# A change to a kernel

A Trainium2 kernel in raw Bass. Each change is traced through the code before it is run; then its result is given, and at the end why.

## The inputs

From the reference program:

~~~python
kernel_name = 'mk_gnn_resnorm_d4_gnn_r32_14f152'
~~~

The reference program's inputs, by name, type and shape:

~~~text
x: float32 [3125, 96]
src: int32 [103125]
dst: int32 [103125]
edge_attr_96: float32 [103125, 96]
L0_gnn_W_self: float32 [96, 96]
L0_gnn_W_neigh: float32 [96, 96]
L0_gnn_b: float32 [96]
L1_gnn_Wq: float32 [96, 96]
L1_gnn_bq: float32 [96]
L1_gnn_Wk: float32 [96, 96]
L1_gnn_bk: float32 [96]
L1_gnn_We: float32 [96, 96]
L1_gnn_be: float32 [96]
L1_gnn_Wv: float32 [96, 96]
L1_gnn_bv: float32 [96]
L2_gnn_weight: float32 [96, 96]
L2_gnn_bias: float32 [96]
L3_gnn_W_lin: float32 [96, 96]
L3_gnn_b_lin: float32 [96]
L3_gnn_W_root: float32 [96, 96]
L3_gnn_b_root: float32 [96]
~~~

## The kernel

This version passes the check below. Parts that the changes do not touch are left out, as marked.

~~~python
# ... lines 1 to 8 stand in the diff
    H = 8
    HD = D // H
    NB = x_in.shape[0] // P
    NR = NB * P
    NT = src_in.shape[1]
    G = 5
    CG = 6
    CT = G * CG
    C = NT // CT
    HT = CT // 2
    KV_RING = 3
    USED0 = KV_RING + 1
# ... lines 21 to 27 stand in the diff
            return ctx.enter_context(nc.sbuf_tensor(name, shape, dt))
        def pb(name, shape, dt=fp32):
            return ctx.enter_context(nc.psum_tensor(name, shape, dt))
        def sem(name):
            return ctx.enter_context(nc.semaphore(name))
        kv_tab = nc.dram_tensor("kv_tab", [NR, 2 * D], fp32, kind="Internal").ap()
        q_tab = nc.dram_tensor("q_tab", [NR, 3 * D], bf16, kind="Internal").ap()
        t2_tab = nc.dram_tensor("t2_tab", [NR, D], fp32, kind="Internal").ap()
        t3_tab = nc.dram_tensor("t3_tab", [NR, D], fp32, kind="Internal").ap()
        WA = D + 1
        WT = D + H
        sums = {0: nc.dram_tensor("sum0", [NR, WA], fp32, kind="Internal").ap(),
                1: nc.dram_tensor("sum1", [NR, WT], fp32, kind="Internal").ap(),
                2: nc.dram_tensor("sum2", [NR, WA], fp32, kind="Internal").ap(),
                3: nc.dram_tensor("sum3", [NR, WA], fp32, kind="Internal").ap()}
        tables = {0: x_in, 2: t2_tab, 3: t3_tab}
        def rows(ap):
            return ap.rearrange("(b p) d -> p b d", p=P)
        ident = sb("ident", [P, P])
# ... lines 47 to 57 stand in the diff
        base0 = sb("base0", [P, C])
# ... lines 59 to 61 left out
        span_m = sb("span_m", [1, 1])
# ... lines 63 to 69 stand in the diff
        outdeg = sb("outdeg", [P, NB])
# ... lines 71 to 80 stand in the diff
        w_edge_t = sb("w_edge_t", [D + 1, D])
        w_gcn_t = sb("w_gcn_t", [D + 1, D])
        w_lr_t = sb("w_lr_t", [D + 1, 2 * D])
# ... lines 84 to 106 stand in the diff
        Q_ps = [bank[2], bank[3]]
        T_ps = [bank[4][:, :].bitcast(bf16), bank[5][:, :].bitcast(bf16)]
        acc = bank[6]
        N_t = [bank[0], bank[1]]
        N_o = [bank[2], bank[3]]
        s_in_x, s_in_e, s_in_w, s_zeroed = sem("in_x"), sem("in_e"), sem("in_w"), sem("zeroed")
        s_zeros = sem("zeros_ready")
        s_pool = sem("pool_step")
        s_ident = sem("ident_ready")
        s_identb = sem("identb_ready")
        s_prep = sem("prep_step")
# ... lines 118 to 123 stand in the diff
                n = f"L{k}_"
                self.idx_ready = [sem(n + f"idx_ready{i}") for i in range(2)]
                self.gathered = [sem(n + f"gathered{i}") for i in range(KV_RING)]
                self.used = sem(n + "used")
                self.oh_ready = sem(n + "onehot")
# ... lines 129 to 134 left out
        L = {k: Agg(k) for k in range(4)}
# ... lines 136 to 143 left out
        s_sqrt_in, s_sqrt = sem("sqrt_input"), sem("sqrt_done")
        s_kvq, s_t2, s_t3, s_final = sem("kvq_ready"), sem("t2_ready"), sem("t3_ready"), sem("final_ready")
        s_stored = sem("stored")
        s_waited = sem("waited")
        sums_whole = [sem(f"sums{k}_whole") for k in range(4)]
# ... lines 149 to 156 stand in the diff
        @block.sync
        def _(sp):
            sp.dma_start(dst_all[:, :], dst_in).then_inc(s_in_e, 16)
            sp.dma_start(src_all[:, :], src_in).then_inc(s_in_e, 16)
            sp.dma_start(xa[:, :, :], rows(x_in)).then_inc(s_in_x, 16)
            for t, w in ((w_self_t, w_self), (w_neigh_t, w_neigh), (w_kvq_t, w_kvq), (w_edge_t, w_edge),
                         (w_gcn_t, w_gcn), (w_lr_t, w_lin_root)):
                sp.dma_start(t[:, :], w).then_inc(s_in_w, 16)
# ... lines 165 to 171 stand in the diff
                sp.dma_start(idx[:, h, :], src_in[:, bass.ds(c * CT + h * HT, HT)]).then_inc(a.idx_ready[h], 16)
            def aggregate(k):
                a = L[k]
                with sp.Fori(0, npass) as p:
                    with sp.Fori(0, C) as c:
                        it = sp.snap(p * C + c)
                        for h in range(2):
# ... lines 179 to 184 stand in the diff
                        it = sp.snap(p * C + c)
# ... lines 186 to 189 left out
                        for g in range(CG):
# ... lines 191 to 193 left out
                            sp.dma_start(ea[0:D, g % KV_RING, :],
                                         ea_in[:, bass.ds(c * (CT * P) + g * (G * P), G * P)]
                                         ).then_inc(a.ea_ready[g % KV_RING], 16)
# ... lines 197 to 243 stand in the diff
                        it = pool.snap(p * C + c)
                        for g in range(CG):
                            h = g // (CG // 2)
                            if g % (CG // 2) == 0:
                                pool.wait_ge(a.idx_ready[h], (it + 1) * 16)
                            wait_alone(pool, a.used, it * CG + g + 2)
# ... lines 250 to 256 stand in the diff
                                b = pool.value_load(base_i[0:1, bass.ds(c, 1)], min_val=0, max_val=LAST_BASE)
                                add_window(a, k, w_sum, b, p * (C + 1) + c)
                    b = pool.value_load(base_i[0:1, C:C + 1], min_val=0, max_val=LAST_BASE)
                    add_window(a, k, w_sum, b, p * (C + 1) + C)
# ... lines 261 to 272 stand in the diff
                with act.Fori(0, NB // 2) as i:
                    for u in range(2):
                        n = i * 2 + (u + m * NB)
                        act.wait_ge(n_tr, n + 1)
                        for k, src in enumerate(ins):
                            last = nc.scalar.copy(xs[:, u, k * D:(k + 1) * D],
                                                  src[:, bass.ds(i * 2 + u, 1), 0:D].rearrange("p o d -> p (o d)"))
                        last.then_inc(n_staged, 1)
                    for u in range(2):
                        n = i * 2 + (u + m * NB)
                        act.wait_ge(n_tr, n + 3)
                        act.wait_ge(n_mm, n + 1)
                        w = len(ins) * P
                        nc.scalar.copy(xT[0:D, u, 0:w], N_t[u][0:D, 0:w]).then_inc(n_xT, 1)
            roots = [0]
            def root(ap):
# ... lines 289 to 296 stand in the diff
            with act.Fori(0, npass) as p:
                with act.Fori(0, C) as c:
# ... lines 299 to 302 left out
                    for g in range(CG):
# ... lines 304 to 308 left out
                        nc.scalar.copy(oh[:, u, :, :].rearrange("p g n -> p (g n)"),
                                       oh_b[:, u, :, :].rearrange("p g n -> p (g n)")).then_inc(a.oh32, 1)
                        act.wait_ge(a.sc, n + 1)
                        nc.scalar.activation(msg[:, u, :, D:WT], sc[:, u, :].rearrange("p (g h) -> p g h", h=H),
# ... lines 313 to 321 stand in the diff
            pe.wait_ge(s_ident, 1)
            pe.wait_ge(s_prep, 4)
            for m in range(2):
                last = nc.tensor.transpose(bank[m][0:C, 0:P], cmin[:, m * C:(m + 1) * C], ident[:, :])
            last.then_inc(s_prep_pe, 1)
            pe.wait_ge(s_prep, 8)
# ... lines 328 to 343 stand in the diff
                with pe.Fori(0, npass) as p:
                    with pe.Fori(0, C) as c:
                        it = pe.snap(p * C + c)
                        pe.wait_ge(a.flush_ready, p * (C + 1) + c + 1)
                        for g in range(CG):
                            r = g % KV_RING
# ... lines 350 to 356 stand in the diff
                pe.wait_ge(n_go, m + 1)
                with pe.Fori(0, NB // 2) as i:
                    for u in range(2):
                        n = i * 2 + (u + m * NB)
                        pe.wait_ge(n_staged, n + 1)
                        pe.wait_ge(n_xT, n + 1)
                        for k in range(len(widths)):
                            last = nc.tensor.transpose(N_t[u][0:D, k * P:(k + 1) * P], xs[:, u, k * D:(k + 1) * D],
                                                       ident[:, :])
                        last.then_inc(n_tr, 1)
                    for u in range(2):
                        n = i * 2 + (u + m * NB)
                        pe.wait_ge(n_xT, n + 3)
                        pe.wait_ge(n_ev, n + 1)
                        for k, (w, w_rows) in enumerate(widths):
# ... lines 372 to 378 stand in the diff
            a = A
            def segment(it, g):
# ... lines 381 to 383 left out
                for j in range(G):
                    last = nc.tensor.matmul(acc[:, 0:WT], oh[:, g % 2, j, :], msg[:, g % 2, j, :],
                                            start=(g == 0 and j == 0), stop=(g == CG - 1 and j == G - 1))
                last.then_inc(a.seg, 1)
            with pe.Fori(0, npass) as p:
                with pe.Fori(0, C) as c:
                    it = pe.snap(p * C + c)
                    for g in range(CG):
                        u, r, n = g % 2, g % KV_RING, it * CG + g
# ... lines 393 to 399 stand in the diff
                        pe.wait_ge(a.ohT_sb, n + 1)
                        for j in range(G):
                            last = nc.tensor.transpose(T_ps[u][:, j * P:(j + 1) * P], oh_b[:, u, j, :], ident_b[:, :])
                        last.then_inc(a.ohT_ps, 1)
# ... lines 404 to 410 left out
                        for j in range(G):
                            for part in range(3):
                                last = nc.tensor.matmul(Q_ps[u][:, j * D:(j + 1) * D], ohT[:, u, j, :],
                                                        q_win[:, part * D:(part + 1) * D],
# ... lines 415 to 424 stand in the diff
                def __init__(self, s, base=0):
                    self.s, self.n, self.base = s, 0, base
                def __call__(self, ins):
                    self.n += 1
# ... lines 429 to 441 stand in the diff
            dve.wait_ge(s_in_e, 32)
            prep(V.tensor_copy(dst_f[:, :], dst_all[:, :]))
# ... lines 444 to 456 left out
            prep(V.tensor_tensor(slot0[:, :].rearrange("p (c t) -> p c t", t=CT),
                                 dst_f[:, :].rearrange("p (c t) -> p c t", t=CT),
# ... lines 459 to 489 stand in the diff
                st = Steps(a.step)
                st(V.tensor_copy(slot[:, :], slot0[:, :]))
                st(V.tensor_copy(base_f[:, :], base0[0:1, :]))
# ... lines 493 to 506 stand in the diff
                dve.wait_ge(a.flushed, (p * (C + 1) + c + 1) * 16)
# ... lines 508 to 514 stand in the diff
                        it = dve.snap(p * C + c)
                        for g in range(CG):
                            dve.wait_ge(a.used, it * CG + g + KV_RING)
                            onehot(oh[:, g % 2, :, :], P, slot, c * CT + g * G).then_inc(a.oh_ready, 1)
                        dve.wait_ge(a.used, (it + 1) * CG + USED0)
                        copy_window(a, p, c, it, WA)
                    close_pass(k, p)
            roots = [0]
            def root(ins):
                roots[0] += 1
                ins.then_inc(s_sqrt_in, 1)
                dve.wait_ge(s_sqrt, roots[0])
# ... lines 527 to 536 left out
            def node(m, n_out, evict):
                with dve.Fori(0, NB // 2) as i:
                    for u in range(2):
                        dve.wait_ge(n_mm, i * 2 + (u + m * NB + 3))
                        evict(i * 2 + u, N_o[u]).then_inc(n_ev, 1)
                dve.wait_ge(n_ev, (m + 1) * NB + 2)
# ... lines 543 to 556 stand in the diff
            V.sem_inc(n_go, 1)
# ... lines 558 to 571 stand in the diff
                dve.wait_ge(a.gathered[r], (it * 2 + g // KV_RING + 1) * (16 * G))
                pr = prod[:, u, :].rearrange("p (g d) -> p g d", g=G)
                V.tensor_tensor(pr, kv[:, r, :, 0:D], E_ps[u][:, 0:G * D].rearrange("p (g d) -> p g d", g=G),
                                ALU.mult).then_inc(a.t1, 1)
# ... lines 576 to 585 left out
            def messages(it, g):
# ... lines 587 to 589 left out
                V.tensor_tensor(msg[:, u, :, 0:D].rearrange("p g (h d) -> p g h d", h=H),
                                kv[:, r, :, D:2 * D].rearrange("p g (h d) -> p g h d", h=H), w,
                                ALU.mult).then_inc(a.used, 1)
            def slots(it, c, g):
                n = it * CG + g
# ... lines 595 to 604 stand in the diff
                        if g:
# ... lines 606 to 610 left out
                    dve.wait_ge(a.seg, (it + 1) * CG + 2)
# ... lines 612 to 618 stand in the diff
            for h in range(H):
                st(V.tensor_tensor(agg[:, :, h * HD:(h + 1) * HD], agg[:, :, h * HD:(h + 1) * HD],
                                   agg[:, :, D + h:D + h + 1].broadcast_to([P, NB, HD]), ALU.mult))
            st(V.tensor_tensor(ya[:, :, :], agg[:, :, 0:D], xa[:, :, :], ALU.add))
# ... lines 623 to 639 stand in the diff
            st(V.tensor_tensor(ya[:, :, :], ya[:, :, :], xa[:, :, :], ALU.add))
            layer_norm(ya[:, :, :], xa[:, :, :])
            V.sem_inc(s_final, 1)
def kernel(x, src, dst, edge_attr_96, L0_gnn_W_self, L0_gnn_W_neigh, L0_gnn_b, L1_gnn_Wq, L1_gnn_bq, L1_gnn_Wk, L1_gnn_bk,
# ... lines 644 to 649 left out
    P, NR, NT, E, N = 128, 26 * 128, 810, 103125, 3125
# ... lines 651 to 675 left out
# ... lines 676 to 681 stand in the diff
~~~

## The check

Each version is built for the chip and then run in the instruction-level simulator with its race detector on. The run must end, and the outputs must be finite and agree with the reference within bounds. A version can fail by a data race, a semaphore race, a deadlock, NaN or inf, wrong values, a read of memory that it has not written, or a refusal by the build. The simulator fills memory that was never written with NaN and refuses most reads of bytes that still belong to an earlier tile.

## Change 1, to the kernel above

~~~diff
--- before.py
+++ after.py
@@ -1,8 +1,9 @@
 import concourse.bass as bass
 from concourse import mybir
 from contextlib import ExitStack
-def residual_gnn_kernel(nc, x_in, src_in, dst_in, ea_in, w_self, w_neigh, w_kvq, w_edge, w_gcn, w_lin_root, out):
+def residual_gnn_kernel(nc, x_in, src_in, dst_in, ea_in, w_self, w_neigh, w_kvq, w_edge, w_gcn, w_lin_root, out, n_nodes, n_edges):
     fp32, bf16, i32 = mybir.dt.float32, mybir.dt.bfloat16, mybir.dt.int32
+    fp16, u8 = mybir.dt.float16, mybir.dt.uint8
     ALU, ACT, AX = mybir.AluOpType, mybir.ActivationFunctionType, mybir.AxisListType.X
     P = 128
     D = 96
@@ -21,7 +22,13 @@
     QSCALE = float(HD) ** -0.5
     PAD_DST = 1 << 20
     LAST_BASE = NR - P
-    PASSES_MAX = (3125 - 1) // P + 1
+    PASSES_MAX = (n_nodes - 1) // P + 1
+    NH = (n_nodes + P - 1) // P
+    SW = 16
+    BT = 3
+    BC = NT // BT
+    KEYS = NH * SW
+    ACT_H = 15
     ctx = ExitStack()
     with ctx:
         def sb(name, shape, dt=fp32):
@@ -47,11 +54,22 @@
         ident_b = sb("ident_b", [P, P], bf16)
         iota_i = sb("iota_i", [P, P], i32)
         iota_f = sb("iota_f", [P, P])
+        key_i = sb("key_i", [P, KEYS], i32)
+        iota_h = sb("iota_h", [P, KEYS], fp16)
+        ones = sb("ones", [P, P])
+        zero_b = sb("zero_b", [P, P], bf16)
+        first_f = sb("first_f", [1, BC])
+        first_i = sb("first_i", [1, BC], i32)
+        degsum = sb("degsum", [P, 1])
+        bad_f = sb("bad_f", [1, 1])
+        bad_i = sb("bad_i", [1, 1], i32)
+        outpart = sb("outpart", [P, NH])
         src_all = sb("src_all", [P, NT], i32)
         dst_all = sb("dst_all", [P, NT], i32)
         dst_f = sb("dst_f", [P, NT])
         slot0 = sb("slot0", [P, NT])
         slot = sb("slot", [P, NT])
+        key = slot
         cmin = sb("cmin", [P, 2 * C])
         cred = sb("cred", [C, 2])
         cwide = sb("cwide", [C, 2, P])
@@ -63,7 +81,6 @@
         span_i = sb("span_i", [1, 1], i32)
         xa = sb("xa", [P, NB, D])
         ya = sb("ya", [P, NB, D])
-        za = sb("za", [P, NB, D])
         agg = sb("agg", [P, NB, WT])
         sq = agg[:, :, 0:D]
         stat = sb("stat", [P, 4, NB])
@@ -71,10 +88,23 @@
         indeg = sb("indeg", [P, NB])
         dinv_out = sb("dinv_out", [P, NB])
         dinv_in = sb("dinv_in", [P, NB])
-        kvq = sb("kvq", [P, NB, 3 * D])
-        qs = sb("qs", [P, NB, 3 * D], bf16)
-        r3 = kvq[:, :, D:2 * D]
-        t3 = kvq[:, :, 0:D]
+        parts = sb("parts", [P, NB, 3 * D + 2], bf16)
+        MID, LOW, HIGH, ONE = 0, D, 2 * D, 3 * D
+        counts = sb("counts", [P, NH, NH * P], u8)
+        area = sb("area", [P, NB * 3 * D])
+        kvq = area[:, :].rearrange("p (b d) -> p b d", d=3 * D)
+        at = 0
+        def carve(n):
+            nonlocal at
+            at += n
+            return area[:, at - n:at]
+        kv = carve(KV_RING * G * 2 * D).rearrange("p (r g d) -> p r g d", r=KV_RING, g=G)
+        oh = carve(2 * G * P).rearrange("p (u g n) -> p u g n", u=2, g=G)
+        ea = carve(KV_RING * G * P).rearrange("p (r n) -> p r n", r=KV_RING)
+        prod = carve(2 * G * D).rearrange("p (u n) -> p u n", u=2)
+        r3 = area[:, (KV_RING * 2 * D + 2 * P) * G:][:, 0:NB * D].rearrange("p (b d) -> p b d", d=D)
+        block_b = area[:, 0:NH * P].bitcast(bf16).rearrange("p (u h n) -> p u h n", u=2, h=NH)
+        key_oh = area[:, 0:BT * KEYS].bitcast(bf16).rearrange("p (u t n) -> p u t n", u=2, t=BT)
         w_self_t = sb("w_self_t", [D + 1, D])
         w_neigh_t = sb("w_neigh_t", [D, D])
         w_kvq_t = sb("w_kvq_t", [D + 1, 3 * D])
@@ -84,23 +114,14 @@
         xs = sb("xs", [P, 2, 2 * D])
         xT = sb("xT", [D + 1, 2, 2 * P])
         idx = sb("idx", [P, 2, HT], i32)
-        kv = sb("kv", [P, KV_RING, G, 2 * D])
-        xg = sb("xg", [P, KV_RING, G, WA])
-        ea = sb("ea", [D + 1, KV_RING, G * P])
-        oh = sb("oh", [P, 2, G, P])
         oh_b = sb("oh_b", [P, 2, G, P], bf16)
         ohT = sb("ohT", [P, 2, G, P], bf16)
         q_land = sb("q_land", [P, 3 * D], bf16)
         q_win = sb("q_win", [P, 3 * D], bf16)
-        prod = sb("prod", [P, 2, G * D])
         sc = sb("sc", [P, 2, G * H])
         msg = sb("msg", [P, 2, G, WT])
         flush = sb("flush", [P, WT])
-        zeros = sb("zeros", [P, NB * WT])
-        lo_i = sb("lo_i", [P, NT], i32)
-        hi_i = sb("hi_i", [P, NT], i32)
         lo_f = sb("lo_f", [P, NT])
-        hi_f = sb("hi_f", [P, NT])
         oh_hi = sb("oh_hi", [P, 2, G, NB], bf16)
         bank = [pb(f"bank{i}", [P, 512]) for i in range(8)]
         E_ps = [bank[0], bank[1]]
@@ -118,6 +139,15 @@
         s_prep_pe = sem("prep_transposed")
         s_base = sem("bases_ready")
         s_deg_oh, s_deg_mm = sem("deg_onehot"), sem("deg_summed")
+        b_clear, b_oh, b_mm, b_fix, b_wr = (sem("counts_clear"), sem("window_onehot"), sem("window_summed"),
+                                            sem("window_joined"), sem("window_written"))
+        d_go, d_cv, d_ca, d_mm, d_ea, d_st, d_ev = (sem("dense_parts"), sem("dense_block_dve"), sem("dense_block_act"),
+                                              sem("dense_product"), sem("dense_high_part"), sem("dense_mid_part"), sem("dense_evicted"))
+        s_degsum, s_total, s_bad = sem("degree_sums"), sem("total"), sem("bad_known")
+        s_outdeg = sem("outdeg_step")
+        d_parts = sem("dense_dve_step")
+        deg_step = sem("outdeg_dve_step")
+        s_tab2, s_tab3 = sem("t2_stored"), sem("t3_stored")
         block = ctx.enter_context(nc.Block())
         class Agg:
             def __init__(self, k):
@@ -149,8 +179,11 @@
         sums_loaded = [sem(f"sums{k}_loaded") for k in range(4)]
         def passes(eng):
             eng.wait_ge(s_base, 1)
-            span = eng.value_load(span_i[0:1, 0:1], min_val=0, max_val=3124)
+            span = eng.value_load(span_i[0:1, 0:1], min_val=0, max_val=n_nodes - 1)
             return eng.snap(span // P + 1, min_val=1, max_val=PASSES_MAX)
+        def load_bad(eng):
+            eng.wait_ge(s_bad, 1)
+            return eng.value_load(bad_i[0:1, 0:1], min_val=0, max_val=1)
         def wait_alone(eng, s, value):
             eng.wait_ge(s, value)
             eng.sem_inc(s_waited, 1)
@@ -165,7 +198,8 @@
             sp.wait_ge(s_zeros, 1)
             for k in range(4):
                 w = sums[k].shape[1]
-                sp.dma_start(sums[k].rearrange("(p b) d -> p (b d)", p=P), zeros[:, 0:NB * w]).then_inc(s_zeroed, 16)
+                sp.dma_start(sums[k].rearrange("(p b) d -> p (b d)", p=P),
+                             agg[:, :, :].rearrange("p b d -> p (b d)")[:, 0:NB * w]).then_inc(s_zeroed, 16)
             npass = passes(sp)
             def load_idx(a, it, c, h):
                 sp.wait_ge(a.used, it * CG + h * (CG // 2) + 1)
@@ -179,6 +213,7 @@
                             load_idx(a, it, c, h)
             def attention():
                 a = A
+                sp.wait_ge(a.go, 2)
                 with sp.Fori(0, npass) as p:
                     wait_alone(sp, a.pass_ready, p + 1)
                     with sp.Fori(0, C) as c:
@@ -197,47 +232,52 @@
             def load_sums(k, w):
                 sp.wait_ge(sums_whole[k], 1)
                 sp.dma_start(agg[:, :, 0:w], rows(sums[k])).then_inc(sums_loaded[k], 16)
-            aggregate(0)
-            load_sums(0, WA)
+            bad = load_bad(sp)
+            with sp.If(bad):
+                aggregate(0)
+                load_sums(0, WA)
             sp.wait_ge(s_kvq, 1)
             sp.dma_start(rows(kv_tab), kvq[:, :, 0:2 * D]).then_inc(s_stored, 16)
-            sp.dma_start(rows(q_tab), qs[:, :, :]).then_inc(s_stored, 16)
+            sp.dma_start(rows(q_tab), parts[:, :, 0:3 * D]).then_inc(s_stored, 16)
             sp.wait_ge(s_stored, 32)
             sp.sem_inc(L[1].go, 1)
             attention()
             load_sums(1, WT)
-            sp.wait_ge(s_t2, 1)
-            sp.dma_start(rows(t2_tab), ya[:, :, :]).then_inc(s_stored, 16)
-            sp.wait_ge(s_stored, 48)
-            sp.sem_inc(L[2].go, 1)
-            aggregate(2)
-            load_sums(2, WA)
-            sp.wait_ge(s_t3, 1)
-            sp.dma_start(rows(t3_tab), t3).then_inc(s_stored, 16)
+            with sp.If(bad):
+                sp.wait_ge(s_t2, 1)
+                sp.dma_start(rows(t2_tab), ya[:, :, :]).then_inc(s_tab2, 16)
+                sp.wait_ge(s_tab2, 16)
+                sp.sem_inc(L[2].go, 1)
+                aggregate(2)
+                load_sums(2, WA)
+            with sp.If(bad):
+                sp.wait_ge(s_t3, 1)
+                sp.dma_start(rows(t3_tab), ya[:, :, :]).then_inc(s_tab3, 16)
+                sp.wait_ge(s_tab3, 16)
+                sp.sem_inc(L[3].go, 1)
+                aggregate(3)
+                load_sums(3, WA)
+            sp.wait_ge(s_final, 1)
+            full = n_nodes // P
+            sp.dma_start(out[0:full * P, :].rearrange("(b p) d -> p b d", p=P), xa[:, 0:full, :]).then_inc(s_stored, 16)
+            sp.dma_start(out[full * P:n_nodes, :], xa[0:n_nodes - full * P, full, :]).then_inc(s_stored, 16)
             sp.wait_ge(s_stored, 64)
-            sp.sem_inc(L[3].go, 1)
-            aggregate(3)
-            load_sums(3, WA)
-            sp.wait_ge(s_final, 1)
-            full = 3125 // P
-            sp.dma_start(out[0:full * P, :].rearrange("(b p) d -> p b d", p=P), xa[:, 0:full, :]).then_inc(s_stored, 16)
-            sp.dma_start(out[full * P:3125, :], xa[0:3125 - full * P, full, :]).then_inc(s_stored, 16)
-            sp.wait_ge(s_stored, 96)
         @block.gpsimd
         def _(pool):
             nc.gpsimd.memset(ident[:, :], 0.0).then_inc(s_pool, 1)
             nc.gpsimd.iota(iota_i[:, :], [[1, P]], base=0, channel_multiplier=0).then_inc(s_pool, 1)
-            pool.wait_ge(s_pool, 2)
+            nc.gpsimd.iota(key_i[:, :], [[1, KEYS]], base=0, channel_multiplier=0).then_inc(s_pool, 1)
+            pool.wait_ge(s_pool, 1)
             nc.gpsimd.affine_select(out=ident[:, :], in_=ident[:, :], compare_op=ALU.not_equal, fill=1.0, base=0,
                                     pattern=[[-1, P]], channel_multiplier=1).then_inc(s_ident, 1)
+            nc.gpsimd.memset(counts[:, :, :].rearrange("p h n -> p (h n)").bitcast(i32), 0).then_inc(b_clear, 1)
             npass = passes(pool)
             def add_window(a, k, w, b, n):
                 pool.wait_ge(a.flush_ready, n + 1)
                 pool.dma_start(sums[k][bass.ds(b, P), :], flush[:, 0:w], accum_op=ALU.add).then_inc(a.flushed, 16)
-            def run(k, table, ring, w_row, w_sum):
+            def run(k, table, w_row, w_sum):
                 a = L[k]
-                if k:
-                    pool.wait_ge(a.go, 1)
+                pool.wait_ge(a.go, 2 if k else 1)
                 with pool.Fori(0, npass) as p:
                     wait_alone(pool, a.pass_ready, p + 1)
                     with pool.Fori(0, C) as c:
@@ -250,7 +290,7 @@
                             for j in range(G):
                                 col = (g % (CG // 2)) * G + j
                                 pool.indirect_dma_start(
-                                    ring[:, g % KV_RING, j, 0:w_row], None, table,
+                                    kv[:, g % KV_RING, j, 0:w_row], None, table,
                                     bass.IndirectOffsetOnAxis(ap=idx[:, h, col:col + 1], axis=0)
                                     ).then_inc(a.gathered[g % KV_RING], 16)
                             if g == 2:
@@ -261,12 +301,39 @@
                 pool.wait_ge(a.flushed, npass * (16 * (C + 1)))
                 nc.gpsimd.sem_inc(sums_whole[k], 1)
             pool.wait_ge(s_zeroed, 64)
-            run(0, x_in, xg, D, WA)
-            run(1, kv_tab, kv, 2 * D, WT)
-            run(2, t2_tab, xg, D, WA)
-            run(3, t3_tab, xg, D, WA)
+            bad = load_bad(pool)
+            with pool.If(bad):
+                run(0, x_in, D, WA)
+            run(1, kv_tab, 2 * D, WT)
+            with pool.If(bad):
+                run(2, t2_tab, D, WA)
+            with pool.If(bad):
+                run(3, t3_tab, D, WA)
         @block.scalar
         def _(act):
+            act.wait_ge(b_clear, 1)
+            with act.Fori(0, BC // 2) as i:
+                for u in range(2):
+                    c = i * 2 + u
+                    first = act.value_load(first_i[0:1, bass.ds(c, 1)], min_val=0, max_val=n_nodes)
+                    act.wait_ge(b_fix, c + 1)
+                    nc.scalar.copy(counts[:, :, bass.ds(first, SW)],
+                                   bank[u][:, 0:KEYS].rearrange("p (h n) -> p h n", n=SW)).then_inc(b_wr, 1)
+            def dense(m):
+                def convert(b, u):
+                    act.wait_ge(d_mm, b + (m * NH + 1))
+                    nc.scalar.copy(block_b[:, u, 0:ACT_H, :], counts[:, 0:ACT_H, bass.ds(b * P, P)]).then_inc(d_ca, 1)
+                def evict(b, u):
+                    act.wait_ge(d_mm, b + (m * NH + 3))
+                    nc.scalar.copy(agg[:, bass.ds(b, 1), 0:WA].rearrange("p o d -> p (o d)"),
+                                   N_o[u][:, HIGH:HIGH + WA]).then_inc(d_ea, 1)
+                act.wait_ge(d_go, m + 1)
+                convert(0, 0)
+                with act.Fori(0, NH // 2) as i:
+                    for u in range(2):
+                        convert(i * 2 + (u + 1), 1 - u)
+                        evict(i * 2 + u, u)
+                evict(NH - 1, 0)
             npass = passes(act)
             def node(m, ins):
                 act.wait_ge(n_go, m + 1)
@@ -289,8 +356,10 @@
                 roots[0] += 1
                 act.wait_ge(s_sqrt_in, roots[0])
                 nc.scalar.activation(ap, ap, ACT.Sqrt).then_inc(s_sqrt, 1)
+            dense(0)
+            bad = load_bad(act)
             root(dinv_in[:, :])
-            node(0, [xa, za])
+            node(0, [xa, agg])
             root(stat[:, 2, :])
             node(1, [xa])
             a = A
@@ -313,9 +382,17 @@
                                              ACT.Exp).then_inc(a.exp, 1)
             root(dinv_out[:, :])
             root(stat[:, 2, :])
-            node(2, [za])
+            with act.If(bad):
+                act.nop()
+            with act.Else():
+                dense(1)
+            node(2, [agg])
             root(stat[:, 2, :])
             node(3, [xa])
+            with act.If(bad):
+                act.nop()
+            with act.Else():
+                dense(2)
             root(stat[:, 2, :])
         @block.tensor
         def _(pe):
@@ -328,16 +405,42 @@
             for m in range(2):
                 last = nc.tensor.transpose(bank[2 + m][:, 0:C], cwide[:, m, :], ident[0:C, 0:C])
             last.then_inc(s_prep_pe, 1)
-            zb = zeros[:, :].bitcast(bf16)
-            pe.wait_ge(s_deg_oh, 1)
-            nc.tensor.matmul(bank[7][:, 0:NB], zb[:, 0:P], zb[:, 0:NB], start=True, stop=False, skip_group_check=True)
-            with pe.Fori(0, NT // (2 * G)) as i:
+            pe.wait_ge(s_prep, 15)
+            nc.tensor.matmul(bank[4][:, 0:BC], ones[0:1, :], first_f[0:1, :], start=True, stop=True).then_inc(s_prep_pe, 1)
+            with pe.Fori(0, BC // 2) as i:
                 for u in range(2):
-                    pe.wait_ge(s_deg_oh, i * 2 + u + 2)
-                    for j in range(G):
-                        last = nc.tensor.matmul(bank[7][:, 0:NB], oh_b[:, u, j, :], oh_hi[:, u, j, :],
-                                                start=False, stop=False, skip_group_check=True)
-                    last.then_inc(s_deg_mm, 1)
+                    c = i * 2 + u
+                    pe.wait_ge(b_oh, c + 1)
+                    pe.wait_ge(b_wr, c + 1)
+                    for t in range(BT):
+                        last = nc.tensor.matmul(bank[u][:, 0:KEYS], oh_b[:, u, t, :], key_oh[:, u, t, :],
+                                                start=(t == 0), stop=(t == BT - 1))
+                    last.then_inc(b_mm, 1)
+            def dense(m):
+                def product(b, u):
+                    n = b + m * NH
+                    pe.wait_ge(d_ca, n + 1)
+                    pe.wait_ge(d_cv, n + 1)
+                    pe.wait_ge(d_ev, n + 1)
+                    for h in range(NH):
+                        last = nc.tensor.matmul(N_o[u][:, 0:ONE + 1], block_b[:, u, h, :], parts[:, h, 0:ONE + 1],
+                                                start=(h == 0), stop=(h == NH - 1))
+                    last.then_inc(d_mm, 1)
+                with pe.Fori(0, NH // 2) as i:
+                    for u in range(2):
+                        product(i * 2 + u, u)
+                product(NH - 1, 0)
+            def out_degrees():
+                pe.wait_ge(s_deg_oh, 1)
+                nc.tensor.matmul(bank[7][:, 0:NB], zero_b[:, :], zero_b[:, 0:NB], start=True, stop=False,
+                                 skip_group_check=True)
+                with pe.Fori(0, NT // (2 * G)) as i:
+                    for u in range(2):
+                        pe.wait_ge(s_deg_oh, i * 2 + u + 2)
+                        for j in range(G):
+                            last = nc.tensor.matmul(bank[7][:, 0:NB], oh_b[:, u, j, :], oh_hi[:, u, j, :],
+                                                    start=False, stop=False, skip_group_check=True)
+                        last.then_inc(s_deg_mm, 1)
             npass = passes(pe)
             def aggregate(k):
                 a = L[k]
@@ -350,7 +453,7 @@
                             pe.wait_ge(a.gathered[r], (it * 2 + g // KV_RING + 1) * (16 * G))
                             pe.wait_ge(a.oh_ready, it * CG + g + 1)
                             for j in range(G):
-                                last = nc.tensor.matmul(acc[:, 0:WA], oh[:, g % 2, j, :], xg[:, r, j, :],
+                                last = nc.tensor.matmul(acc[:, 0:WA], oh[:, g % 2, j, :], kv[:, r, j, 0:WA],
                                                         start=(g == 0 and j == 0), stop=(g == CG - 1 and j == G - 1))
                             last.then_inc(a.used, 1)
             def node(m, widths, n_out):
@@ -372,7 +475,12 @@
                             last = nc.tensor.matmul(N_o[u][:, 0:n_out], xT[0:w_rows, u, k * P:(k + 1) * P], w[:, :],
                                                     start=(k == 0), stop=(k == len(widths) - 1))
                         last.then_inc(n_mm, 1)
-            aggregate(0)
+            dense(0)
+            pe.wait_ge(s_degsum, 1)
+            nc.tensor.matmul(bank[4][0:1, 0:1], degsum[:, :], ones[:, 0:1], start=True, stop=True).then_inc(s_total, 1)
+            bad = load_bad(pe)
+            with pe.If(bad):
+                aggregate(0)
             pe.wait_ge(s_in_w, 96)
             node(0, [(w_self_t, D + 1), (w_neigh_t, D)], D)
             node(1, [(w_kvq_t, D + 1)], 3 * D)
@@ -393,7 +501,7 @@
                         pe.wait_ge(a.ea_ready[r], (it * 2 + g // KV_RING + 1) * 16)
                         pe.wait_ge(a.t1, n + 1)
                         for j in range(G):
-                            last = nc.tensor.matmul(E_ps[u][:, j * D:(j + 1) * D], ea[:, r, j * P:(j + 1) * P],
+                            last = nc.tensor.matmul(E_ps[u][:, j * D:(j + 1) * D], ea[0:D + 1, r, j * P:(j + 1) * P],
                                                     w_edge_t[:, :], start=True, stop=True)
                         last.then_inc(a.e_done, 1)
                         pe.wait_ge(a.oh_ready, n + 1)
@@ -415,10 +523,18 @@
                                                         start=(part == 0), stop=(part == 2))
                         last.then_inc(a.q_done, 1)
                     segment(it, CG - 1)
-            aggregate(2)
+            with pe.If(bad):
+                out_degrees()
+            with pe.If(bad):
+                aggregate(2)
+            with pe.Else():
+                dense(1)
             node(2, [(w_gcn_t, D + 1)], D)
             node(3, [(w_lr_t, D + 1)], 2 * D)
-            aggregate(3)
+            with pe.If(bad):
+                aggregate(3)
+            with pe.Else():
+                dense(2)
         @block.vector
         def _(dve):
             class Steps:
@@ -429,13 +545,15 @@
                     ins.then_inc(self.s, 1)
                     dve.wait_ge(self.s, self.base + self.n)
             V = nc.vector
-            V.memset(zeros[:, :], 0.0).then_inc(s_zeros, 1)
+            V.memset(agg[:, :, :], 0.0).then_inc(s_zeros, 1)
             for s_ in (n_tr, n_xT, n_mm, n_ev):
                 V.sem_inc(s_, 2)
             for k in range(4):
                 V.sem_inc(L[k].used, USED0)
             V.sem_inc(A.e_done, KV_RING)
             V.sem_inc(A.qwin, 1)
+            for s_ in (b_wr, d_mm, d_ev):
+                V.sem_inc(s_, 2)
             for s_ in (A.oh32, A.ohT_ps, A.ohT_sb, A.q_done, A.t1, A.t2, A.seg):
                 V.sem_inc(s_, 2)
             prep = Steps(s_prep)
@@ -459,31 +577,97 @@
                                  base0[:, :].unsqueeze(2).broadcast_to([P, C, CT]), ALU.subtract))
             prep(V.memset(base_i[:, :], 0))
             V.tensor_copy(span_i[:, :], span_m[:, :]).then_inc(s_base, 1)
+            prep(V.memset(ones[:, :], 1.0))
+            prep(V.tensor_scalar(first_f[:, :], dst_f[0:1, :].rearrange("p (c t) -> p c t", t=BT)[:, :, 0], float(n_nodes),
+                                 None, ALU.min))
             dve.wait_ge(s_ident, 1)
             prep(V.tensor_copy(ident_b[:, :], ident[:, :]))
             prep(V.tensor_copy(iota_f[:, :], iota_i[:, :]))
-            for t in (xT,):
-                prep(V.memset(t[D:D + 1, :, :], 1.0))
-            prep(V.memset(ea[D:D + 1, :, :], 1.0))
-            prep(V.memset(xg[:, :, :, D:WA], 1.0))
-            prep(V.tensor_scalar(lo_i[:, :], src_all[:, :], P - 1, None, ALU.bitwise_and))
-            prep(V.tensor_scalar(hi_i[:, :], src_all[:, :], 7, None, ALU.logical_shift_right))
-            prep(V.tensor_copy(lo_f[:, :], lo_i[:, :]))
-            prep(V.tensor_copy(hi_f[:, :], hi_i[:, :]))
-            prep(V.tensor_scalar(dst_f[:, :], dst_f[:, :], float(PAD_DST), float(PAD_DST), ALU.is_ge, ALU.mult))
-            prep(V.tensor_tensor(hi_f[:, :], hi_f[:, :], dst_f[:, :], ALU.add))
-            V.sem_inc(s_deg_oh, 1)
-            V.sem_inc(s_deg_mm, 2)
+            prep(V.tensor_copy(iota_h[:, :], key_i[:, :]))
+            prep(V.memset(zero_b[:, :], 0.0))
+            prep(V.memset(xT[D:D + 1, :, :], 1.0))
+            prep(V.tensor_scalar(dst_all[:, :], src_all[:, :], P - 1, None, ALU.bitwise_and))
+            prep(V.tensor_scalar(src_all[:, :], src_all[:, :], 7, None, ALU.logical_shift_right))
+            prep(V.tensor_copy(lo_f[:, :], dst_all[:, :]))
+            dve.wait_ge(s_prep_pe, 3)
+            prep(V.tensor_copy(first_i[:, :], first_f[:, :]))
+            prep(V.tensor_tensor(key[:, :].rearrange("p (c t) -> p c t", t=BT),
+                                 dst_f[:, :].rearrange("p (c t) -> p c t", t=BT),
+                                 bank[4][:, 0:BC].unsqueeze(2).broadcast_to([P, BC, BT]), ALU.subtract))
+            prep(V.tensor_scalar(dst_f[:, :], key[:, :], float(SW), float(PAD_DST), ALU.is_ge, ALU.mult))
+            prep(V.tensor_tensor(dst_f[:, :], dst_f[:, :], key[:, :], ALU.add))
+            prep(V.tensor_scalar(key[:, :], key[:, :], 0.0, float(PAD_DST), ALU.is_lt, ALU.mult))
+            prep(V.tensor_tensor(dst_f[:, :], dst_f[:, :], key[:, :], ALU.add))
+            prep(V.scalar_tensor_tensor(out=key[:, :], in0=src_all[:, :], scalar=float(SW), in1=dst_f[:, :],
+                                        op0=ALU.mult, op1=ALU.add))
             def onehot(dst, width, vals, at):
                 return V.tensor_tensor(dst, iota_f[:, 0:width].unsqueeze(1).broadcast_to([P, G, width]),
                                        vals[:, bass.ds(at, G)].unsqueeze(2).broadcast_to([P, G, width]), ALU.is_equal)
-            with dve.Fori(0, NT // (2 * G)) as i:
+            def window_onehots(c, u):
+                for t in range(BT):
+                    V.tensor_scalar(oh_b[:, u, t, :], iota_h[:, 0:P], lo_f[:, bass.ds(c * BT + t, 1)], None, ALU.is_equal)
+                    last = V.tensor_scalar(key_oh[:, u, t, :], iota_h[:, :], key[:, bass.ds(c * BT + t, 1)], None,
+                                           ALU.is_equal)
+                last.then_inc(b_oh, 1)
+            def join(c, u):
+                first = dve.value_load(first_i[0:1, bass.ds(c, 1)], min_val=0, max_val=n_nodes)
+                dve.wait_ge(b_mm, c + 1)
+                dve.wait_ge(b_wr, c + 2)
+                shared = bank[u][:, 0:KEYS].rearrange("p (h n) -> p h n", n=SW)[:, :, 0]
+                V.tensor_tensor(shared, shared, counts[:, :, bass.ds(first, 1)].rearrange("p h o -> p (h o)"),
+                                ALU.add).then_inc(b_fix, 1)
+            dve.wait_ge(b_clear, 1)
+            window_onehots(0, 0)
+            with dve.Fori(0, BC // 2 - 1) as i:
                 for u in range(2):
-                    dve.wait_ge(s_deg_mm, i * 2 + u + 1)
-                    onehot(oh_b[:, u, :, :], P, lo_f, (i * 2 + u) * G)
-                    onehot(oh_hi[:, u, :, :], NB, hi_f, (i * 2 + u) * G).then_inc(s_deg_oh, 1)
-            dve.wait_ge(s_deg_mm, NT // G + 2)
-            prep(V.tensor_scalar(outdeg[:, :], bank[7][:, 0:NB], 1.0, None, ALU.max))
+                    window_onehots(i * 2 + (u + 1), 1 - u)
+                    join(i * 2 + u, u)
+            window_onehots(BC - 1, 1)
+            join(BC - 2, 0)
+            join(BC - 1, 1)
+            dve.wait_ge(b_wr, BC + 2)
+            def split(src, rest, st):
+                st(V.tensor_copy(parts[:, :, HIGH:HIGH + D], src))
+                st(V.tensor_tensor(rest, src, parts[:, :, HIGH:HIGH + D], ALU.subtract))
+                st(V.tensor_copy(parts[:, :, MID:MID + D], rest))
+                st(V.tensor_tensor(rest, rest, parts[:, :, MID:MID + D], ALU.subtract))
+                st(V.tensor_copy(parts[:, :, LOW:LOW + D], rest))
+            def dense(m, src, st):
+                split(src, agg[:, :, 0:D], st)
+                st(V.memset(agg[:, NH:NB, :], 0.0))
+                st(V.memset(parts[:, :, ONE:ONE + 1], 1.0))
+                V.sem_inc(d_go, 1)
+                def convert(b, u):
+                    dve.wait_ge(d_mm, b + (m * NH + 1))
+                    V.tensor_copy(block_b[:, u, ACT_H:NH, :], counts[:, ACT_H:NH, bass.ds(b * P, P)]).then_inc(d_cv, 1)
+                def evict(b, u):
+                    n = b + m * NH
+                    row = agg[:, bass.ds(b, 1), 0:D].rearrange("p o d -> p (o d)")
+                    dve.wait_ge(d_mm, n + 3)
+                    dve.wait_ge(d_ea, n + 1)
+                    V.tensor_tensor(row, row, N_o[u][:, MID:MID + D], ALU.add).then_inc(d_st, 1)
+                    dve.wait_ge(d_st, n + 1)
+                    V.tensor_tensor(row, row, N_o[u][:, LOW:LOW + D], ALU.add).then_inc(d_ev, 1)
+                convert(0, 0)
+                with dve.Fori(0, NH // 2) as i:
+                    for u in range(2):
+                        convert(i * 2 + (u + 1), 1 - u)
+                        evict(i * 2 + u, u)
+                evict(NH - 1, 0)
+                dve.wait_ge(d_ev, (m + 1) * NH + 2)
+            def out_degrees():
+                st = Steps(deg_step)
+                st(V.tensor_scalar(slot[:, :], slot0[:, :], float(n_nodes), float(PAD_DST), ALU.is_ge, ALU.mult))
+                st(V.tensor_tensor(slot[:, :], slot[:, :], src_all[:, :], ALU.add))
+                V.sem_inc(s_deg_oh, 1)
+                V.sem_inc(s_deg_mm, 2)
+                with dve.Fori(0, NT // (2 * G)) as i:
+                    for u in range(2):
+                        dve.wait_ge(s_deg_mm, i * 2 + u + 1)
+                        onehot(oh_b[:, u, :, :], P, lo_f, (i * 2 + u) * G)
+                        onehot(oh_hi[:, u, :, :], NB, slot, (i * 2 + u) * G).then_inc(s_deg_oh, 1)
+                dve.wait_ge(s_deg_mm, NT // G + 2)
+                st(V.tensor_scalar(outdeg[:, :], bank[7][:, 0:NB], 1.0, None, ALU.max))
             npass = passes(dve)
             def start_pass_state(k):
                 a = L[k]
@@ -493,14 +677,14 @@
                 return st
             def open_pass(k, p):
                 a = L[k]
-                st = Steps(a.step, p * 4 + 2)
+                st = Steps(a.step, p * 4 + 3)
                 st(V.tensor_scalar(base_i[0:1, 1:C + 1], base_f[:, :], float(LAST_BASE), None, ALU.min))
                 st(V.memset(flush[:, :], 0.0))
                 V.sem_inc(a.pass_ready, 1)
                 V.sem_inc(a.flush_ready, 1)
             def close_pass(k, p):
                 dve.wait_ge(L[k].flushed, (p + 1) * (16 * (C + 1)))
-                st = Steps(L[k].step, p * 4 + 4)
+                st = Steps(L[k].step, p * 4 + 5)
                 st(V.tensor_scalar(slot[:, :], slot[:, :], float(-P), None, ALU.add))
                 st(V.tensor_scalar(base_f[:, :], base_f[:, :], float(P), None, ALU.add))
             def copy_window(a, p, c, n, w):
@@ -508,7 +692,9 @@
                 V.tensor_copy(flush[:, 0:w], acc[:, 0:w]).then_inc(a.flush_ready, 1)
             def aggregate(k):
                 a = L[k]
-                start_pass_state(k)
+                pass_state = start_pass_state(k)
+                pass_state(V.memset(kv[:, :, :, D:WA], 1.0))
+                V.sem_inc(a.go, 1)
                 with dve.Fori(0, npass) as p:
                     open_pass(k, p)
                     with dve.Fori(0, C) as c:
@@ -543,14 +729,29 @@
             st = Steps(n_step)
             def blk(t, b, w=D):
                 return t[:, bass.ds(b, 1), 0:w].rearrange("p o d -> p (o d)")
-            aggregate(0)
-            dve.wait_ge(sums_loaded[0], 16)
+            def dense_or_edges(k, m):
+                with dve.If(bad):
+                    aggregate(k)
+                    dve.wait_ge(sums_loaded[k], 16)
+                with dve.Else():
+                    dense(m, ya[:, :, :], Steps(d_parts, 7 * (m - 1)))
+            dve.wait_ge(s_in_x, 16)
+            dve.wait_ge(s_zeroed, 64)
+            dense(0, xa[:, :, :], st)
+            V.reduce_sum(degsum[:, :], agg[:, :, D:WA].rearrange("p b o -> p (b o)"), AX).then_inc(s_degsum, 1)
+            dve.wait_ge(s_total, 1)
+            st(V.tensor_scalar(bad_f[:, :], bank[4][0:1, 0:1], float(n_edges), None, ALU.not_equal))
+            V.tensor_copy(bad_i[:, :], bad_f[:, :]).then_inc(s_bad, 1)
+            bad = load_bad(dve)
+            with dve.If(bad):
+                aggregate(0)
+                dve.wait_ge(sums_loaded[0], 16)
             st(V.tensor_scalar(indeg[:, :], agg[:, :, D:WA].rearrange("p b o -> p (b o)"), 1.0, None, ALU.max))
             root(V.tensor_copy(dinv_in[:, :], indeg[:, :]))
             st(V.reciprocal(dinv_in[:, :], dinv_in[:, :]))
             st(V.reciprocal(stat[:, 0, :], indeg[:, :]))
             dve.wait_ge(s_in_x, 16)
-            V.tensor_tensor(za[:, :, :], agg[:, :, 0:D], stat[:, 0, :].unsqueeze(2).broadcast_to([P, NB, D]),
+            V.tensor_tensor(agg[:, :, 0:D], agg[:, :, 0:D], stat[:, 0, :].unsqueeze(2).broadcast_to([P, NB, D]),
                             ALU.mult).then_inc(n_go, 1)
             node(0, D, lambda b, ps: V.tensor_tensor(blk(ya, b), blk(xa, b), ps[:, 0:D], ALU.add))
             layer_norm(ya[:, :, :], xa[:, :, :])
@@ -558,14 +759,13 @@
             node(1, 3 * D, lambda b, ps: V.tensor_copy(blk(kvq, b, 3 * D), ps[:, 0:3 * D]))
             q = kvq[:, :, 2 * D:3 * D]
             st(V.tensor_scalar(q, q, QSCALE, None, ALU.mult))
-            for part in range(3):
-                piece = qs[:, :, part * D:(part + 1) * D]
-                st(V.tensor_copy(piece, q))
-                if part < 2:
-                    st(V.tensor_tensor(q, q, piece, ALU.subtract))
+            split(q, q, st)
             V.sem_inc(s_kvq, 1)
             a = A
-            start_pass_state(1)
+            pass_state = start_pass_state(1)
+            dve.wait_ge(s_stored, 32)
+            pass_state(V.memset(ea[D:D + 1, :, :], 1.0))
+            V.sem_inc(a.go, 1)
             def scores(it, g):
                 u, r, n = g % 2, g % KV_RING, it * CG + g
                 dve.wait_ge(a.e_done, n + KV_RING + 1)
@@ -595,10 +795,15 @@
                 dve.wait_ge(a.ohT_ps, n + 1)
                 dve.wait_ge(a.oh32, n + 1)
                 onehot(oh_b[:, g % 2, :, :], P, slot, c * CT + g * G).then_inc(a.oh_ready, 1)
+            SLICE = (n_nodes + C - 1) // C
             with dve.Fori(0, npass) as p:
                 open_pass(1, p)
+                V.memset(outdeg[:, :], 0.0).then_inc(s_outdeg, 1)
                 with dve.Fori(0, C) as c:
                     it = dve.snap(p * C + c)
+                    V.tensor_reduce(outpart[:, :], counts[:, :, bass.ds(c * SLICE, SLICE)], AX, ALU.add).then_inc(s_outdeg, 1)
+                    dve.wait_ge(s_outdeg, p * (2 * C + 1) + c * 2 + 2)
+                    V.tensor_tensor(outdeg[:, 0:NH], outdeg[:, 0:NH], outpart[:, :], ALU.add).then_inc(s_outdeg, 1)
                     slots(it, c, 0)
                     for g in range(CG):
                         scores(it, g)
@@ -612,7 +817,9 @@
                     copy_window(a, p, c, it, WT)
                 close_pass(1, p)
             dve.wait_ge(sums_loaded[1], 16)
-            root(V.tensor_copy(dinv_out[:, :], outdeg[:, :]))
+            with dve.If(bad):
+                out_degrees()
+            root(V.tensor_scalar(dinv_out[:, :], outdeg[:, :], 1.0, None, ALU.max))
             st(V.reciprocal(dinv_out[:, :], dinv_out[:, :]))
             st(V.tensor_scalar(agg[:, :, D:WT], agg[:, :, D:WT], 1e-6, None, ALU.add))
             st(V.reciprocal(agg[:, :, D:WT], agg[:, :, D:WT]))
@@ -623,17 +830,21 @@
             layer_norm(ya[:, :, :], xa[:, :, :])
             V.tensor_tensor(ya[:, :, :], xa[:, :, :], dinv_out[:, :].unsqueeze(2).broadcast_to([P, NB, D]),
                             ALU.mult).then_inc(s_t2, 1)
-            aggregate(2)
-            dve.wait_ge(sums_loaded[2], 16)
-            V.tensor_tensor(za[:, :, :], agg[:, :, 0:D], dinv_in[:, :].unsqueeze(2).broadcast_to([P, NB, D]),
+            dve.wait_ge(s_t2, 1)
+            dense_or_edges(2, 1)
+            V.tensor_tensor(agg[:, :, 0:D], agg[:, :, 0:D], dinv_in[:, :].unsqueeze(2).broadcast_to([P, NB, D]),
                             ALU.mult).then_inc(n_go, 1)
             node(2, D, lambda b, ps: V.tensor_tensor(blk(ya, b), blk(xa, b), ps[:, 0:D], ALU.add))
             layer_norm(ya[:, :, :], xa[:, :, :])
             V.sem_inc(n_go, 1)
-            node(3, 2 * D, lambda b, ps: V.tensor_copy(blk(kvq, b, 2 * D), ps[:, 0:2 * D]))
-            V.tensor_tensor(t3, t3, dinv_in[:, :].unsqueeze(2).broadcast_to([P, NB, D]), ALU.mult).then_inc(s_t3, 1)
-            aggregate(3)
-            dve.wait_ge(sums_loaded[3], 16)
+            def evict3(b, ps):
+                V.tensor_copy(blk(r3, b), ps[:, D:2 * D])
+                return V.tensor_copy(blk(ya, b), ps[:, 0:D])
+            node(3, 2 * D, evict3)
+            V.tensor_tensor(ya[:, :, :], ya[:, :, :], dinv_in[:, :].unsqueeze(2).broadcast_to([P, NB, D]),
+                            ALU.mult).then_inc(s_t3, 1)
+            dve.wait_ge(s_t3, 1)
+            dense_or_edges(3, 2)
             st(V.tensor_tensor(ya[:, :, :], agg[:, :, 0:D], dinv_in[:, :].unsqueeze(2).broadcast_to([P, NB, D]), ALU.mult))
             st(V.tensor_tensor(ya[:, :, :], ya[:, :, :], r3, ALU.add))
             st(V.tensor_scalar(ya[:, :, :], ya[:, :, :], 0.0, None, ALU.max))
@@ -676,6 +887,6 @@
     nc = bacc.Bacc("TRN2", target_bir_lowering=False, num_devices=1)
     args = [nc.dram_tensor(n, list(a.shape), mb.dt.from_np(a.dtype), kind="ExternalInput").ap() for n, a in arrays.items()]
     out = nc.dram_tensor("out", [N, 96], mb.dt.float32, kind="ExternalOutput").ap()
-    residual_gnn_kernel(nc, *args, out)
+    residual_gnn_kernel(nc, *args, out, N, E)
     r = run_bass_kernel_spmd(nc, [arrays], core_ids=[0])
     return r.results[0]["out"]
~~~

### Trace

1. The diff, hunk by hunk.
 - Header: adds `n_nodes`, `n_edges`, fp16/u8, NH=25, SW=16, BT=3, BC=270, KEYS=400, ACT_H=15.
 - Buffers: adds `key_i`, `iota_h`, `ones`, `zero_b`, `first_f`, `first_i`, `outpart`, `counts` (u8, 25 x 3200), `parts`, `area`. `kv`, `oh`, `ea`, `prod`, `r3`, `block_b`, `key_oh` become views of `area`; `za`, `xg`, `qs`, `zeros`, `hi_*`, `lo_i` go.
 - Semaphores: adds `b_*`, `d_*`, `s_bad`, `s_tab2`, `s_tab3` and others.
 - SP: zeros come from `agg`; branches on `bad`; stores are recounted.
 - Pool: adds an iota and the clear of `counts`; the `s_pool` wait goes from 2 to 1.
 - ACT: adds a loop that writes `counts` windows through `first_i`, then `dense`.
 - PE: adds a broadcast of `first_f` into bank 4, window matmuls in banks 0 and 1, dense products in banks 2 and 3.
 - DVE: new prep steps, `window_onehots`, `join`, `split`, `dense`, out-degrees from `counts`.

2. Views of `area`, 26*288 = 7488 words. `kv` is 0..2880, `oh` 2880..4160, `ea` 4160..6080, `prod` 6080..7040. `r3` starts at (576+256)*5 = 4160 and ends at 6656. `block_b` takes 3200 words = 6400 bf16 = 2*25*128, and `key_oh` 1200 words = 2*3*400. Does `r3` meet live data in the last stage? `aggregate(3)` touches `kv` and `oh`, and `dense(2)` touches words below 3200, so neither reaches 4160. Closed.

3. Space: `counts` 80000, `area` 29952, `parts` 15080, `agg` 10816, `xa` and `ya` 19968, six NT arrays 19440, the rest near 28000. That is about 203 kB against about 208 KiB; the margin exceeds 5 KiB.

4. Pool: `pool.wait_ge(s_pool, 1)` precedes `affine_select`, which needs only the `ident` memset, the first increment on that queue. DVE reads `iota_i` and `key_i` after `s_ident`. Could an iota still be running? The Trainium skill's GPSIMD page says that a core starts its next instruction only after finishing its share of the previous one, and that completion needs all eight cores. `s_ident` from the later `affine_select` therefore follows both iotas. Closed.

5. Window pipeline, DVE against PE. At c=0 `window_onehots(0, 0)` gives `b_oh`=1, and PE's `b_wr >= 1` is met by the preset 2. At c=2 PE needs `b_wr >= 3`, which is window 0 written out of bank 0. `join(c)` waits for `b_mm >= c+1` and `b_wr >= c+2`, so window c-1 is in `counts` before its shared column is read. At c=267 the loop makes one-hots 268; then 269 and joins 268 and 269 follow. One-hots c+1 reuse the half of chunk c-1, whose `b_mm` the join of c-1 awaited. Closed.

6. ACT's side of the same pipeline:
 `act.wait_ge(b_clear, 1)`
 `first = act.value_load(first_i[0:1, bass.ds(c, 1)], ...)`
 `act.wait_ge(b_fix, c + 1)`
 Who writes `first_i` before the load at c=0? The writer is DVE: `prep(V.tensor_copy(first_i[:, :], first_f[:, :]))`, after `dve.wait_ge(s_prep_pe, 3)`. Is there a path from that write to ACT's first load? ACT has met only `b_clear`, which Pool raises on the memset of `counts`. Pool has waited only on `s_pool` by then, so `b_clear` carries no DVE progress. `passes(act)`, with its `s_base` wait, comes after this loop, and `b_fix` is awaited after the load. No edge exists.

7. Later trips: at c=1 ACT has passed `b_fix >= 1`, which DVE raises in `join(0)`, after `first_i` was written. At c=135 and c=269 the same holds. Only the load at c=0 is unordered, but it decides where window 0 lands. `join` on DVE loads the same word safely, because `prep` waits for its own step.

8. Could timing cover it? DVE reaches `first_i` after the edge DMAs, a run of 810-wide prep steps and three PE results. Pool reaches `b_clear` after a 20000-word memset. Both are independent tens-of-microseconds chains, and nothing forces one ahead. The overview page of the Trainium skill says the engines run in parallel and synchronise only by semaphores, so an order by duration is no order. If ACT is early, the word was never written and holds fill.

9. Dense product. `convert(b)` waits for `d_mm >= b + m*NH + 1` with preset 2, so product b-2 has freed its half; 25 converts, 25 products and 25 evictions match the loops. ACT writes `agg[b, 0:97]` from columns 192..288, the high part plus the count. DVE waits for `d_ea` before reading the same bank, and PE waits for `d_ev >= n+1` before rewriting it. At m=1, n=25 uses half 0 again after n=24, but `d_go` is raised only after `d_ev` reached 27. Closed.

10. `Steps(d_parts, 7 * (m - 1))`: `split` has 5 steps and two memsets follow, giving 7. `agg` as zero source: DVE waits for `s_zeroed >= 64` before `dense(0)` writes it. Closed.

11. PE's `s_prep >= 15` must cover `ones` and `first_f`; the earlier prep calls are in left-out lines, so the count cannot be formed here and carries no weight.

12. The in-place `agg` feeding `node(0)` and `node(2)` is safe: `n_go` follows the multiply, and layer norm's scratch use follows `n_ev`. Stores: 32 after kvq plus 32 for the output reach the 64 awaited.

13. Weighing: the single open fault is ACT's first load of `first_i`, missing an order on every schedule. Whether it also returns fill depends on timing, so an unwritten read is the second reading. The forecast is that the race detector reports DVE's write against ACT's load of `first_i`.

Verdict before the run: it fails with a data race (chance of passing: 13 in 100).

### Result

The version failed with a data race.

~~~text
RaceCondition: Single-core race (core 0)
READ(first_i) without proper synchronization with prior op WRITE(first_i) which is DVE instruction #26, but this READ is only synchronized with DVE instructions through #0.
Prior Instruction I-2863 : DVE TensorCopy wait:S[prep_transposed]>=3 out=[dt.int32@first_i_set:[[270, 1], [1, 270]]] in=[dt.float32@first_f_set:[[270, 1], [1, 270]]]  update:S[prep_step]++1
Current Instruction I-1196 : ACT TensorLoad out=[R[Activation_tmp_load_first_i_1189]] in=[dt.int32@first_i_set:R[Activation_tmp_1194][[270, 1], [1, 1]], dt.int32@first_i_set:R[Activation_tpb_base_hi][[270, 1], [1, 1]]] 
~~~

## Trying a fix

Step 6 of the trace found this fault: the READ is ACT's value_load of first_i, the WRITE is DVE instruction #26, and b_clear leaves ACT at DVE #0. A repair must carry the finished write to ACT before its first load; a dedicated semaphore depends on no hidden prep count.

~~~diff
--- before.py
+++ after.py
@@ -146,4 +146,5 @@
         s_degsum, s_total, s_bad = sem("degree_sums"), sem("total"), sem("bad_known")
         s_outdeg = sem("outdeg_step")
+        s_first = sem("first_ready")
         d_parts = sem("dense_dve_step")
         deg_step = sem("outdeg_dve_step")
@@ -313,4 +314,5 @@
         def _(act):
             act.wait_ge(b_clear, 1)
+            act.wait_ge(s_first, 1)
             with act.Fori(0, BC // 2) as i:
                 for u in range(2):
@@ -592,4 +594,5 @@
             dve.wait_ge(s_prep_pe, 3)
             prep(V.tensor_copy(first_i[:, :], first_f[:, :]))
+            V.sem_inc(s_first, 1)
             prep(V.tensor_tensor(key[:, :].rearrange("p (c t) -> p c t", t=BT),
                                  dst_f[:, :].rearrange("p (c t) -> p c t", t=BT),
~~~

`prep` waits until the copy into `first_i` has completed, and only then is `s_first` raised, so all ACT loads of the array follow its write. DVE needs nothing from ACT before that increment, so no cycle of waits arises. The patch costs one more semaphore and no memory. The main risk is a second fault in the later dense or attention stages, which the early stop hid; the printed waits there recount well. Chance of passing: 77 in 100.

The patched version passed the check.

The run confirms the new order in the simulator; the patched version was not run on a chip. The patch cures the fault: `s_first` rises after `prep` has waited for the copy, and ACT waits for it once. It gives up no part of the change, only ACT's head start on the first load. Moving `act.wait_ge(b_fix, c + 1)` in front of the load would also order it, but each load would then wait for its join.

## Why change 1 failed

The deciding rule, from the overview page of the Trainium skill, is that engines run in parallel and synchronise only through semaphores. Before the change ACT had no such table: its first printed register load was of `span_i` in `passes`, behind `eng.wait_ge(s_base, 1)`, which DVE raises on the copy that writes `span_i`. A chip has the hazard too: an early load could place window 0 at a stale column. Whether timing would let it happen was not run.

The trace in hindsight. Step 6 decided it, and step 7 rightly limits the fault to c=0. Step 8 is loose in calling the two chains independent: DVE waits on Pool's `s_ident` before it writes `first_i`, though that does not order the write before `b_clear`. Its "tens-of-microseconds chains" is a guess at durations, and the verdict needs neither. Step 11 rested on left-out lines and settled nothing; the passing run shows no fault there in the simulator. Step 3's conclusion that the buffers fit is borne out, since the build produced a program; its byte total is not shown.

To carry over. When an engine gains a register load from an SBUF table, trace every wait before the first load back to the engine that writes the table; a wait on a third engine's clear that carries none of the writer's progress, or one placed after the load, orders nothing for that first trip.
